# A change to a kernel

A Trainium2 kernel in raw Bass. Each change is traced through the code before it is run; then its result is given, and at the end why.

## The inputs

The reference program's inputs, by name, type and shape:

~~~text
x: float32 [32, 56, 256]
ctx_512: float32 [32, 1500, 64]
L0_xattn_Wq: float32 [2048, 256]
L0_xattn_w_kc_q: float32 [16, 128, 192]
L0_xattn_w_kc_kv: float32 [16, 128, 64]
L0_xattn_W_qr: float32 [16, 192, 64]
L0_xattn_W_kr: float32 [16, 64, 64]
L0_xattn_Wo: float32 [256, 2048]
L0_ffn_gate_weight: float32 [16, 256]
L0_ffn_expert_bias: float32 [16]
L0_ffn_gate_proj: float32 [16, 128, 256]
L0_ffn_up_proj: float32 [16, 128, 256]
L0_ffn_down_proj: float32 [16, 256, 128]
L0_ffn_shared_gate: float32 [128, 256]
L0_ffn_shared_up: float32 [128, 256]
L0_ffn_shared_down: float32 [256, 128]
L1_xattn_Wq: float32 [2048, 256]
L1_xattn_w_kc_q: float32 [16, 128, 192]
L1_xattn_w_kc_kv: float32 [16, 128, 64]
L1_xattn_W_qr: float32 [16, 192, 64]
L1_xattn_W_kr: float32 [16, 64, 64]
L1_xattn_Wo: float32 [256, 2048]
L1_ffn_gate_w: float32 [8, 256]
L1_ffn_w_up: float32 [704, 256]
L1_ffn_w_gate: float32 [704, 256]
L1_ffn_w_down: float32 [256, 704]
L1_ffn_up_A: float32 [8, 16, 256]
L1_ffn_up_B: float32 [8, 704, 16]
L1_ffn_gate_A: float32 [8, 16, 256]
L1_ffn_gate_B: float32 [8, 704, 16]
L1_ffn_down_A: float32 [8, 16, 704]
L1_ffn_down_B: float32 [8, 256, 16]
~~~

## The kernel

This version passes the check below. Parts that the changes do not touch are left out, as marked.

~~~python
from contextlib import ExitStack
import concourse.bass as bass
import numpy as np
from concourse import mybir
ALU = mybir.AluOpType
ACT = mybir.ActivationFunctionType
AX = mybir.AxisListType
F32 = mybir.dt.float32
F32R = mybir.dt.float32r
B, S, L, D = 32, 56, 1500, 256
H, HK, DC, DCQ, DR = 16, 128, 64, 192, 64
BG = 8
G = B // BG
NT = BG * S
NQ = H * S
HQ = NQ // 2
LT, LP = 12, 125
LB = L // 3
KT = D // 128
HALF = DCQ // 2
# ... lines 21 to 23 left out
E0, TOP0, GRP0 = 16, 4, 4
E1, RANK = 8, 16
I0 = 128
HID = 704
MT = -(-HID // 128)
# ... lines 29 to 44 left out
def schedule(layer):
    steps = []
    spin = [0]
    def add(kind, *key, region=None):
        steps.append((kind, key, region))
# ... lines 50 to 52 left out
    def keys(j):
        for c in range(3):
            add("keyT", j, c, region=turn())
    def maxima(j, tiles):
        for t in tiles:
            for c in range(3):
                add("smax", j, t, c, region=turn())
# ... lines 60 to 69 stand in the diff
    keys(0)
    done = 0
    ahead = 3 if layer == 0 else 2
    for h in range(H + ahead):
        if h + SPLIT_AHEAD < H:
            add("wsplit", h + SPLIT_AHEAD)
        if layer == 0:
            if h < H:
                add("qwide", h, region=h % 2)
            if 2 <= h < H + 2:
# ... lines 80 to 88 left out
    last = None
    for c in range(3):
        add("kone", 0, c)
    for j in range(BG):
        ahead = [(row, c) for row in range(NMAX) for c in range(3)] if j + 1 < BG else []
        for t in range(LT):
# ... lines 95 to 111 left out
            last = (j, t)
# ... lines 113 to 123 left out
    add("mix", *last)
    add("context", BG - 1)
    add("norm", BG - 1, region=turn())
# ... lines 127 to 135 stand in the diff
            add("esplit", i)
        add("gateup", 0, region=0)
        add("hidden", 0)
        add("esplit", 2)
        add("gateup", 1, region=1)
        add("down", 0)
        add("gateup", 2, region=0)
        add("cwT", region=3)
        for i in range(1, E0 + 1):
            if i > 2:
                add("gateup", i, region=i % 2)
            add("weight", i, region=3 + i % 2)
            if i > 1:
                add("down", i - 1)
# ... lines 150 to 156 stand in the diff
        add("tokw", region=1)
        for m in range(MT):
            for slot in range(2):
# ... lines 160 to 168 stand in the diff
        self.full, self.empty, self.at, self.before = filled, drained, {}, {}
        used = [0] * len(filled)
        for kind, key, region in steps:
# ... lines 172 to 180 left out
    def filled(self, kind, *key):
        r, n = self.at[kind, key]
        return self.full[r], n
    def drained(self, kind, *key):
        r, n = self.at[kind, key]
        return self.empty[r], n
    def signal_filled(self, kind, *key):
        return self.full[self.at[kind, key][0]], 1
    def signal_drained(self, kind, *key):
        return self.empty[self.at[kind, key][0]], 1
# ... lines 191 to 205 left out
def build_program(nc, a, scratch, out, x_mid):
    top = ExitStack()
    with top:
        def sb(name, shape, dt=F32, stack=top):
            return stack.enter_context(nc.sbuf_tensor(name, shape, dt))
        wide = [top.enter_context(nc.psum_tensor(f"wide{i}", [128, 2, 512], F32)) for i in range(2)]
        single = [top.enter_context(nc.psum_tensor(f"single{i}", [128, 512], F32)) for i in range(4)]
        region = wide + single
# ... lines 214 to 216 left out
        mean_w = sb("mean_w", [128, 128])
        eps = sb("eps", [128, 1])
        cosk = sb("cosk", [LP, LT, DC])
        sink = sb("sink", [LP, LT, DC])
        tie4 = sb("tie4", [TR, 16])
        tie8 = sb("tie8", [TR, 64])
# ... lines 223 to 234 stand in the diff
               "tok_exp", "mask_ready", "lora_acc", "lora_z", "out_ready", "premix"])
        sems = {n: top.enter_context(nc.semaphore(n)) for n in group_names}
        nums = [s.num for s in sems.values()]
        group_range = range(min(nums), max(nums) + 1)
        setup_nums = [s.num for s in setup_sems.values()]
        setup_range = range(min(setup_nums), max(setup_nums) + 1)
        assert len(group_range) == len(nums) and len(setup_range) == len(setup_nums)
        with nc.Block() as block:
            load = setup_sems["load"]
            @block.sync
            def _(sp):
                for dst, name in ((cosk, "cosk"), (sink, "sink")):
                    sp.dma_start(dst[:].rearrange("p a b -> p (a b)"), a[name]).then_inc(load, 16)
                sp.dma_start(ident[:], a["ident"]).then_inc(load, 16)
                for dst, name in ((tie4, "tie4"), (tie8, "tie8"), (tie16, "tie16"), (bias0, "bias")):
                    src = a[name]
                    sp.dma_start(dst[:], src.broadcast_to([TR, src.shape[1]])).then_inc(load, 16)
                sp.wait_ge(load, 7 * 16)
            @block.vector
            def _(dve):
                nc.vector.memset(ones[:], 1.0)
                nc.vector.memset(mean_w[:], 1.0 / D)
                nc.vector.memset(eps[:], EPS)
                nc.vector.memset(pick[:].bitcast(F32), 0.0).then_inc(setup_sems["setup_const"], 1)
                dve.wait_ge(setup_sems["setup_const"], 1)
                dve.wait_ge(load, 7 * 16)
                for r in (0, 32):
                    nc.vector.tensor_copy(pick[r:r + E0, :], ident[r:r + E0, r:r + E0])
        nc.all_engine_barrier(sems_to_clear=setup_range)
        merge_weights(nc, a, scratch, region, setup_sems, setup_range, sb)
        for layer in range(2):
# ... lines 266 to 270 left out
def merge_weights(nc, a, scratch, region, sems, sems_range, sb):
    full, copied, stored = sems["setup_full"], [sems["setup_copied_0"], sems["setup_copied_1"]], sems["setup_stored"]
# ... lines 273 to 278 left out
    with ExitStack() as stack:
# ... lines 280 to 283 left out
        m = {(0, "w1"): sb("w1_product", [128, KT, H, DCQ], stack=stack), (0, "w2"): sb("w2_product0", [HALF, 2, H, 2 * DC], stack=stack),
             (0, "wvo"): sb("wvo_product0", [128, H // 2, D], stack=stack), (1, "wvo"): sb("wvo_product1", [128, H // 2, D], stack=stack)}
# ... lines 286 to 288 left out
        m[1, "w2"] = sb("w2_product1", [HALF, 2, H, 2 * DC], stack=stack)
# ... lines 290 to 297 left out
        with nc.Block() as block:
            @block.sync
            def _(sp):
                for layer in range(2):
                    for kind in ("w2", "wvo", "w1"):
                        for name in weights_of[kind]:
                            sp.dma_start(raw[layer][name][:].rearrange("p h f -> p (h f)"), a[f"{name}{layer}"])\
                                .then_inc(sems[f"setup_{kind}_{layer}"], 16)
                stores = 0
                for layer, kind, _ in stages:
                    if kind != "w1t" and (layer, kind) != (1, "w2"):
                        for k in range(2):
                            sp.wait_ge(copied[k], (last_of(layer, kind) + 1 - k) // 2)
                        if kind == "wvo":
                            sp.dma_start(scratch["wvo"][layer], m[layer, kind][:].rearrange("p h f -> p (h f)")).then_inc(stored, 16)
                        else:
                            sp.dma_start(scratch[kind].rearrange("h p (k q) -> p k h q", k=2), m[layer, kind][:]).then_inc(stored, 16)
                        stores += 1
                sp.wait_ge(stored, 16 * stores)
            @block.tensor
            def _(pe):
                for i, (layer, kind, h, c) in enumerate(items):
                    bank = banks[i % 8]
                    if h == 0 and c == 0:
                        if kind in weights_of:
                            pe.wait_ge(sems[f"setup_{kind[:2] if kind == 'w1t' else kind}_{layer}"], 32)
                        else:
                            for k in range(2):
                                pe.wait_ge(copied[k], (i + 1 - k) // 2)
                    if i >= 8:
                        pe.wait_ge(copied[i % 2], (i - 8) // 2 + 1)
                    r = raw[layer]
                    if kind == "w2":
                        mm = pe.matmul(bank[0:HALF, 0:2 * DC], r["wqr"][:, h, c * HALF:(c + 1) * HALF],
                                       r["wkr"][:, h, :].unsqueeze(1).broadcast_to([DR, 2, DC]), start=True, stop=True)
                    elif kind == "w1":
                        mm = pe.matmul(bank[:, 0:DCQ], r["wq"][:, h, c * 128:(c + 1) * 128], r["kcq"][:, h, :], start=True, stop=True)
                    elif kind == "w1t":
                        mm = pe.matmul(bank[0:HALF, 0:D], r["kcq"][:, h, c * HALF:(c + 1) * HALF], r["wq"][:, h, :], start=True, stop=True)
                    elif kind == "wvo":
                        p = 64 * (h // (H // 2))
                        mm = pe.matmul(bank[p:p + DC, 0:D], r["kckv"][:, h, :], r["wo"][:, h, :], start=True, stop=True)
                    else:
                        for k in range(2):
                            mm = pe.matmul(bank[:, 0:2 * DC], m[1, "w1t"][:, k, h, c * 128:(c + 1) * 128], m[1, "w2"][:, k, h, :],
                                           start=(k == 0), stop=(k == 1))
                    mm.then_inc(full, 1)
# ... lines 345 to 351 left out
            def _(act):
                copies(act, 0, lambda dst, src: nc.scalar.activation(dst, src, ACT.Copy))
            @block.vector
            def _(dve):
                copies(dve, 1, nc.vector.tensor_copy)
        nc.all_engine_barrier(sems_to_clear=sems_range)
def run_layer(nc, layer, a, scratch, x_mid, out, sems, group_range, setup_sems, setup_range, sb, stack, region, mix_acc, c):
# ... lines 359 to 366 left out
    HSLOT = HSLOTS[layer]
# ... lines 368 to 372 left out
    kparts = buf("kparts", [128, 2, L], F32R)
# ... lines 374 to 377 left out
    table_probe = buf("table_probe", [128, 4])
# ... lines 379 to 382 left out
    x_in = buf("x_in", [128, KT, NT])
    x_cen = buf("x_cen", [128, KT, NT])
    x_std = buf("x_std", [128, NT])
    x_rstd = buf("x_rstd", [128, NT])
    x_n = buf("x_n", [128, KT, NT])
    x_sq = x_n
    x_res = buf("x_res", [128, KT, NT])
    x_high = buf("x_high", [128, KT, NT], F32R)
    x_low = buf("x_low", [128, KT, NT], F32R)
    if layer == 0:
# ... lines 393 to 396 left out
        w2 = buf("w2", [HALF, HSLOT, 2, 2 * DC])
# ... lines 398 to 401 left out
    with ExitStack() as attention:
# ... lines 403 to 405 left out
        qhigh = sb("qhigh" + n, [128, BG, NQ], F32R, stack=attention)
# ... lines 407 to 443 left out
    else:
# ... lines 445 to 462 left out
        for name, width in (("down", D), ("downA", 128)):
            w[name] = buf("w_" + name, [128, MT, width])
            src = a["f_" + name]
            ffn_loads.append((w[name][:, 0:whole, :], src[0:whole * 128, :].rearrange("(m p) e -> p m e", p=128)))
            ffn_loads.append((w[name][0:HID - whole * 128, whole, :], src[whole * 128:HID, :]))
        split_names = ("upA", "gateA", "up", "gate", "upB", "gateB")
    x_src = a["x"] if layer == 0 else x_mid
    x_dst = x_mid if layer == 0 else out
# ... lines 471 to 482 stand in the diff
            if layer == 0:
# ... lines 484 to 496 stand in the diff
            @block.sync
            def _(sp):
                def weights_of(i):
                    if i >= WSLOT:
                        sp.wait_ge(s["down_done"], i - WSLOT + 1)
                    sp.dma_start(wexp_in[:, i % WSLOT, :], a["experts"][i]).then_inc(s[f"weights_loaded_{i % WSLOT}"], 16)
                sp.dma_start(raw[:, 1, :, :].rearrange("p t d -> p (t d)"), a["ctx"][BG * g + 1]).then_inc(s["ctx_loaded_1"], 16)
                def head_weights(h):
                    source = scratch["w1" if layer == 0 else "wabs"][h]
                    sp.dma_start(w_in[:, h % HSLOT, :, :].rearrange("p k q -> p (k q)"), source).then_inc(s[f"head_loaded_{h % HSLOT}"], 16)
                def second_weights(h):
                    sp.dma_start(w2[:, h % HSLOT, :, :].rearrange("p k q -> p (k q)"), scratch["w2"][h]).then_inc(s[f"second_loaded_{h % HSLOT}"], 16)
# ... lines 509 to 513 left out
                for kind, key, _ in steps:
                    if kind == ("qwide", "query")[layer] and key[0] + HSLOT < H:
                        sp.wait_ge(*R.filled(kind, key[0]))
                        head_weights(key[0] + HSLOT)
                    if kind == "query" and layer == 0 and key[0] + HSLOT < H:
                        sp.wait_ge(*R.filled("query", key[0]))
                        second_weights(key[0] + HSLOT)
                    if kind == "rope" and key[0] + 2 <= BG:
                        j = key[0] + 2
                        sp.wait_ge(s["rope_done"], key[0] + 1)
                        sem = s[f"ctx_loaded_{j}"] if j < BG else s["next_loaded"]
                        sp.dma_start(raw[:, j % 2, :, :].rearrange("p t d -> p (t d)"), a["ctx"][BG * g + j]).then_inc(sem, 16)
                    if kind == "maxT":
                        j, = key
                        sp.wait_ge(*R.drained("maxT", j))
                        sp.dma_start(qlow[DC:DC + 1, j, :].bitcast(F32), maxrow[:, j % 2, :].bitcast(F32)).then_inc(s["shift_loaded"], 16)
                    if kind == "attn":
                        sp.wait_ge(*R.filled("norm", BG - 1))
# ... lines 532 to 534 left out
                        for dst, src in ffn_loads:
                            sp.dma_start(dst, src).then_inc(s["ffn_loaded"], 16)
                        sp.wait_ge(*R.drained("attn"))
                        sp.dma_start(x_in[:], x_src[g + 1]).then_inc(s["next_loaded"], 16)
                if layer == 0:
# ... lines 540 to 546 stand in the diff
            def _(pe):
                def split_product(dst, w_hi, w_lo, x_hi, x_lo, start, stop):
                    pe.matmul(dst, w_hi, x_hi, start=start, stop=False)
                    pe.matmul(dst, w_lo, x_hi, start=False, stop=False)
                    return pe.matmul(dst, w_hi, x_lo, start=False, stop=stop)
                for kind, key, reg in steps:
                    if reg is not None:
# ... lines 554 to 569 stand in the diff
                        pe.wait_ge(s["rope_done"], j + 1)
                        for i in range(4):
                            mm = pe.transpose(acc[0:DC, i * LP:(i + 1) * LP], kv[:, j % 3, 4 * b + i, :], c["ident"][0:LP, 0:LP])
# ... lines 573 to 580 stand in the diff
                            for k in range(KT):
                                mm = split_product(acc[0:HALF, half, 0:NT], w_high[:, h % HSLOT, k, cols], w_low[:, h % HSLOT, k, cols],
                                                   x_high[:, k, :], x_low[:, k, :], k == 0, k == KT - 1)
                        mm.then_inc(*R.signal_filled(kind, *key))
                    elif kind == "query":
                        h, = key
                        dst = acc[:, 0, 0:NT] if reg < 2 else acc[:, 0:NT]
                        if layer == 0:
                            pe.wait_ge(s["qrot"], 2 * (h + 1))
                            pe.wait_ge(s[f"second_loaded_{h % HSLOT}"], 16 * (h // HSLOT + 1))
# ... lines 591 to 598 stand in the diff
                                                   x_high[:, k, :], x_low[:, k, :], k == 0, k == KT - 1)
                        mm.then_inc(*R.signal_filled(kind, *key))
                    elif kind == "smax":
                        j, t, b = key
                        if b == 0:
                            pe.wait_ge(*R.drained("query", head_rows(t)))
                            if t == 0:
                                for i in range(3):
                                    pe.wait_ge(*R.drained("keyT", j, i))
                        pe.matmul(acc[:, 0:LB], qhigh[:, j, t * 128:(t + 1) * 128], kparts[:, kdst(j), b * LB:(b + 1) * LB],
# ... lines 609 to 614 left out
                    elif kind == "score":
                        j, t = key
                        if t == 0:
                            pe.wait_ge(s["shift_loaded"], 16 * (j + 1))
                            pe.wait_ge(*R.drained("query", H - 1))
                        pe.wait_ge(s["keyone"], 3 * j + t // 4 + 1)
                        cols = slice(t * LP, (t + 1) * LP)
# ... lines 622 to 628 left out
                    elif kind == "mix":
                        j, t = key
                        if t == 0 and j:
                            pe.wait_ge(s["mixed"], j)
                        if t == 0 and not j:
                            last = H - 1 if layer == 0 else max(h for h in range(H) if h % 3 == 2)
                            pe.wait_ge(*R.drained("query", last))
                        pe.wait_ge(*R.drained("score", j, t))
# ... lines 637 to 640 left out
                    elif kind == "norm":
                        j, = key
                        pe.wait_ge(s["dve_sum"], vector_sums(j + 1))
# ... lines 644 to 647 left out
                    elif kind == "attn":
                        pe.wait_ge(s["ctx_ready"], BG)
                        for m in range(KT):
                            for i in range(H // 2):
                                if m == 0 and i == H // 4:
                                    pe.wait_ge(s["ctx_ready"], BG + 1)
                                mm = pe.matmul(acc[:, m, 0:NT].rearrange("p (j s) -> p j s", j=BG), w["wvo"][:, i, m * 128:(m + 1) * 128],
                                               ctx_n[:, :, i * S:(i + 1) * S], start=(i == 0), stop=(i == H // 2 - 1))
                            if m == 0:
# ... lines 657 to 663 stand in the diff
                                               start=(k == 0), stop=(k == KT - 1))
                        mm.then_inc(*R.signal_filled(kind, *key))
# ... lines 666 to 672 stand in the diff
                                at = slice((half * KT + k) * I0, (half * KT + k + 1) * I0)
                                mm = split_product(acc[:, half, 0:NT], wexp_high[:, i % WSLOT, at], wexp_low[:, i % WSLOT, at],
                                                   x_high[:, k, :], x_low[:, k, :], k == 0, k == KT - 1)
                        mm.then_inc(*R.signal_filled(kind, *key))
                    elif kind == "weight":
                        i, = key
                        if i == 1:
                            pe.wait_ge(*R.drained("cwT"))
                        pe.matmul(acc[:, 0:NT], c["pick"][:, i - 1:i].broadcast_to([32 + E0, 128]), cwT[:], start=True, stop=True)\
                            .then_inc(*R.signal_filled(kind, *key))
                    elif kind == "cwT":
                        pe.wait_ge(s["routed"], 1)
                        for r in range(RT):
                            mm = pe.matmul(acc[0:E0, r * TR:(r + 1) * TR], cw[:, r, :], c["ident"][0:TR, 0:TR], start=True, stop=True)
                        mm.then_inc(*R.signal_filled(kind, *key))
# ... lines 688 to 694 stand in the diff
                            mm = split_product(region[(2, 5)[m]][:, 0:NT], wexp_high[:, i % WSLOT, at], wexp_low[:, i % WSLOT, at],
# ... lines 696 to 702 stand in the diff
                                mm = split_product(acc[:, half, 0:NT], w[name + "_high"][:, k, :], w[name][:, k, :],
                                                   x_high[:, k, :], x_low[:, k, :], k == 0, k == KT - 1)
                        mm.then_inc(*R.signal_filled(kind, *key))
                    elif kind == "tokw":
                        for slot in range(2):
                            for r in range(RT):
                                mm = pe.matmul(acc[:, slot, r * TR:(r + 1) * TR], tokw[:, slot, r:r + 1].broadcast_to([TR, 128]), c["ident"][0:TR, 0:TR],
# ... lines 710 to 718 left out
                    elif kind == "gateup":
                        m, slot = key
                        M = min(128, HID - m * 128)
                        cols = slice(m * 128, m * 128 + M)
# ... lines 723 to 725 left out
                        elif slot == 0:
                            pe.wait_ge(*R.drained("gateup", m - 1, 1))
                        for half, (base, low) in enumerate((("up", "upB"), ("gate", "gateB"))):
                            dst = acc[0:M, half, 0:NT]
                            if slot == 0:
                                for k in range(KT):
                                    split_product(dst, w[base + "_high"][:, k, cols], w[base][:, k, cols], x_high[:, k, :], x_low[:, k, :], k == 0, False)
                            mm = split_product(dst, w[low + "_high"][:, cols], w[low][:, cols], lora_high[:, slot, half, :], lora_low[:, slot, half, :], slot == 1, True)
                        mm.then_inc(*R.signal_filled(kind, *key))
                    elif kind == "down":
# ... lines 736 to 742 stand in the diff
                                      start=(m == 0), stop=(m == MT - 1))
                        pe.wait_ge(s["acc_done"], m + 1)
                        for q in range(KT):
# ... lines 746 to 755 left out
            @block.scalar
            def _(act):
                for kind, key, reg in steps:
# ... lines 759 to 778 stand in the diff
                        nc.scalar.activation(wexp_high[:, i % WSLOT, :], wexp_in[:, i % WSLOT, :], ACT.Copy).then_inc(s["e_high"], 1)
                    elif kind == "hidden":
                        i, = key
                        if i:
                            act.wait_ge(*R.drained("gateup", i))
# ... lines 784 to 787 left out
                        nc.scalar.activation(hid_high[:, i % 2, :], hid[:, i % 2, :], ACT.Copy).then_inc(s["hid_high"], 1)
                    elif kind == "cwT":
                        act.wait_ge(*R.filled(kind))
                        nc.scalar.activation(cwT[0:E0, :], acc[0:E0, 0:NT], ACT.Copy).then_inc(s["cw_high"], 1)
                    elif kind == "attn" and layer == 1:
                        act.wait_ge(s["ffn_loaded"], 16 * len(ffn_loads))
                        for name in split_names:
                            nc.scalar.activation(w[name + "_high"][:], w[name + "_in"][:], ACT.Copy).then_inc(s["ffn_high"], 1)
                    elif kind == "mask":
                        act.wait_ge(s["lora_in"], 3)
                        act.wait_ge(*R.drained("lora"))
                        for slot in range(2):
                            nc.scalar.activation(lora_high[:, slot, :, :], lora_in[:, slot, :, :], ACT.Copy).then_inc(s["lora_high"], 1)
                    elif kind == "keyT":
                        j, b = key
                        cols = slice(b * LB, (b + 1) * LB)
                        act.wait_ge(*R.filled(kind, *key))
                        nc.scalar.activation(kparts[0:DC, kdst(j), cols], acc[0:DC, 0:LB], ACT.Copy).then_inc(s["keyh"], 1)
                    elif kind == "kone":
                        j, b = key
                        cols = slice(b * LB, (b + 1) * LB)
# ... lines 809 to 812 left out
                    elif kind == "query":
                        h, = key
                        src = acc[:, 0, 0:NT] if reg < 2 else acc[:, 0:NT]
# ... lines 816 to 834 left out
                                act.wait_ge(s["dve_sum"], vector_sums(jo) + max(1, to - pool_tiles(jo)))
# ... lines 836 to 853 left out
                    elif kind == "tokw":
                        act.wait_ge(s["tok_step"], 2)
                        nc.scalar.activation(tok[:], tok[:], ACT.Exp).then_inc(s["tok_exp"], 1)
                    elif kind == "gateup" and layer == 0:
                        i, = key
                        act.wait_ge(*R.filled(kind, *key))
                        if i >= 2:
                            if i == 2:
                                act.wait_ge(s["shared_hid"], 1)
                            act.wait_ge(*R.drained(kind, i - 2))
                        nc.scalar.activation(gact[:, i % 2, :], acc[:, 0, 0:NT], ACT.Silu).then_inc(s["gate_act"], 1)
                        if i == 0:
                            nc.scalar.activation(shared_up[:], acc[:, 1, 0:NT], ACT.Copy).then_inc(*R.signal_drained(kind, *key))
                    elif kind == "gateup":
                        m, slot = key
                        M = min(128, HID - m * 128)
                        if slot == 0:
                            act.wait_ge(*R.filled(kind, *key))
                            gate_src = acc[0:M, 0, 0:NT]
                        else:
                            act.wait_ge(*R.drained(kind, *key))
# ... lines 875 to 878 left out
            @block.gpsimd
            def _(pool):
                for kind, key, reg in steps:
                    if kind == "wsplit":
                        h, = key
# ... lines 884 to 891 stand in the diff
                        w_slot = wexp_low[:, i % WSLOT, :]
                        pool.wait_ge(s["e_high"], i + 1)
                        nc.gpsimd.tensor_tensor(w_slot, wexp_in[:, i % WSLOT, :], wexp_high[:, i % WSLOT, :].bitcast(F32), ALU.subtract).then_inc(s["e_low"], 1)
                    elif kind == "gateup" and layer == 0 and key[0] == 0:
                        pool.wait_ge(s["gate_act"], 1)
                        pool.wait_ge(*R.drained(kind, 0))
                        nc.gpsimd.tensor_tensor(hid[:, 0, :], gact[:, 0, :], shared_up[:], ALU.mult).then_inc(s["shared_hid"], 1)
                    elif kind == "hidden" and key[0] == 0:
                        pool.wait_ge(s["hid_high"], 1)
                        nc.gpsimd.tensor_tensor(hid_low[:, 0, :], hid[:, 0, :], hid_high[:, 0, :].bitcast(F32), ALU.subtract).then_inc(s["hid_low"], 1)
# ... lines 902 to 906 left out
                    elif kind == "rotate":
# ... lines 908 to 914 left out
                        nc.gpsimd.tensor_tensor(rope_s[:, :, 0:hd], r[:, :, hd:DC], c["sink"][:, :, 0:hd], ALU.mult).then_inc(s["rope_sin"], 1)
                        nc.gpsimd.tensor_tensor(rope_s[:, :, hd:DC], r[:, :, 0:hd], c["sink"][:, :, hd:DC], ALU.mult).then_inc(s["rope_sin"], 1)
                    elif kind == "qwide":
                        h, = key
                        pool.wait_ge(s["qcos"], h + 1)
                        pool.wait_ge(*R.drained("qwide", h))
# ... lines 921 to 938 left out
                            nc.gpsimd.tensor_tensor(dst, first_in, prob[:, n_ % NPROB, :], ALU.add).then_inc(s["pool_sum"], 1)
                    elif kind == "gateup" and layer == 1 and key[1] == 1:
                        m, _ = key
                        M = min(128, HID - m * 128)
# ... lines 943 to 948 left out
            def _(dve):
# ... lines 950 to 967 left out
                for kind, key, reg in steps:
                    if reg is not None:
                        acc = region[reg]
                    if kind == "rope":
# ... lines 972 to 976 left out
                        V.tensor_tensor(rope_c[:], r, c["cosk"][:], ALU.mult).then_inc(s["rope_cos"], 1)
                        dve.wait_ge(s["rope_cos"], j + 1)
                        dve.wait_ge(s["rope_sin"], 2 * (j + 1))
                        if j >= 3:
# ... lines 981 to 1011 stand in the diff
                        dve.wait_ge(s["cw_high"], 1)
                        V.tensor_tensor(cwT[32:32 + E0, :], acc[0:E0, 0:NT], cwT[0:E0, :].bitcast(F32), ALU.subtract).then_inc(*R.signal_drained(kind))
                    elif kind == "hidden":
# ... lines 1015 to 1018 left out
                        V.tensor_tensor(hid_low[:, i % 2, :], hid[:, i % 2, :], hid_high[:, i % 2, :].bitcast(F32), ALU.subtract).then_inc(s["hid_low"], 1)
                    elif kind == "qwide":
                        h, = key
                        src = acc[0:HALF, :, 0:NT]
                        dve.wait_ge(*R.filled(kind, *key))
                        if h >= 2:
                            dve.wait_ge(s["qrot"], 2 * (h - 1))
                        V.tensor_tensor(qa[:, h % 2, :, :], src, cosq[:], ALU.mult).then_inc(s["qcos"], 1)
                        V.tensor_tensor(qb[:, h % 2, :, :], src, sinq[:], ALU.mult).then_inc(*R.signal_drained(kind, *key))
                    elif kind == "query":
                        h, = key
                        cols = slice(h * S, (h + 1) * S)
                        src = acc[0:DC, 0, 0:NT] if reg < 2 else acc[0:DC, 0:NT]
                        dve.wait_ge(s["qhigh"], h + 1)
                        V.tensor_tensor(qlow[0:DC, :, cols], src.rearrange("p (j s) -> p j s", j=BG), qhigh[0:DC, :, cols].bitcast(F32), ALU.subtract)\
                            .then_inc(*R.signal_drained(kind, *key))
                    elif kind == "smax":
                        j, t, b = key
                        dve.wait_ge(*R.filled(kind, *key))
                        V.tensor_reduce(maxpart[:, j % 2, t, b:b + 1], acc[:, 0:LB], AX.X, ALU.max).then_inc(*R.signal_drained(kind, *key))
# ... lines 1039 to 1056 left out
                                dve.wait_ge(s["dve_sum"], vector_sums(j) + t - pool_tiles(j) - 1)
                                first_in = dst
                            V.tensor_tensor(dst, first_in, prob[:, n_ % NPROB, :], ALU.add).then_inc(s["dve_sum"], 1)
# ... lines 1060 to 1062 left out
                        dve.wait_ge(s["pool_sum"], pool_sums(j) + pool_tiles(j) - 1)
                        V.tensor_tensor(sum_dve[:], sum_dve[:], sum_pool[:, j % 2, :], ALU.add).then_inc(s["dve_sum"], 1)
                    elif kind == "share":
                        j, part = key
# ... lines 1067 to 1070 left out
                        if j == BG - 1 and part >= 2:
                            cols = slice((part - 2) * HQ // 2, (part - 1) * HQ // 2)
# ... lines 1073 to 1075 left out
                        elif part < 2:
                            cols = slice(part * HQ // 2, (part + 1) * HQ // 2)
# ... lines 1078 to 1156 left out
                    elif kind == "weight":
# ... lines 1158 to 1164 left out
                        V.tensor_tensor(hid[:, i % 2, :], gact[:, i % 2, :], up, ALU.mult).then_inc(*R.signal_drained("gateup", i))
                    elif kind == "gateup":
                        m, slot = key
                        M = min(128, HID - m * 128)
                        if slot == 0:
                            dve.wait_ge(s["gate_act"], 2 * m + 1)
                            V.tensor_tensor(sact[0:M, 0, :], sact[0:M, 0, :], acc[0:M, 1, 0:NT], ALU.mult)\
                                .then_inc(*R.signal_drained(kind, *key))
                            dve.wait_ge(*R.drained(kind, *key))
                        else:
                            dve.wait_ge(*R.filled(kind, *key))
# ... lines 1176 to 1179 left out
                            V.tensor_tensor(gate_up[0:M, :, :], gate_up[0:M, :, :], acc[0:M, :, 0:NT], ALU.add)\
                                .then_inc(*R.signal_drained(kind, *key))
                            dve.wait_ge(s["gate_act"], 2 * m + 2)
                            V.tensor_tensor(sact[0:M, 1, :], sact[0:M, 1, :], gate_up[0:M, 1, :], ALU.mult).then_inc(s["gate_up"], 1)
# ... lines 1184 to 1186 left out
                        V.tensor_tensor(hid[0:M, m % 2, slot, :], sact[0:M, slot, :], tokc[0:M, slot, :], ALU.mult)\
                            .then_inc(s["hid_ready"], 1)
                    elif kind == "loradown":
                        dve.wait_ge(s["down_done"], MT)
                        for slot in range(2):
                            V.scalar_tensor_tensor(out=lora_z[:, slot, :], in0=region[3 + 2 * slot][:, 0:NT], scalar=2.0,
                                                   in1=maskT[:, slot, :], op0=ALU.mult, op1=ALU.mult).then_inc(s["lora_z"], 1)
# ... lines 1194 to 1200 stand in the diff
    import concourse.bacc as bacc
    from concourse.bass_utils import run_bass_kernel_spmd
    def arr(x):
# ... lines 1204 to 1243 left out
    x_mid = nc.dram_tensor("x_mid", [G + 1, 128, KT, NT], F32).ap()
# ... lines 1245 to 1250 left out
~~~

## The check

Each version is built for the chip and then run in the instruction-level simulator with its race detector on. The run must end, and the outputs must be finite and agree with the reference within bounds. A version can fail by a data race, a semaphore race, a deadlock, NaN or inf, wrong values, a read of memory that it has not written, or a refusal by the build. The simulator fills memory that was never written with NaN and refuses most reads of bytes that still belong to an earlier tile.

## Change 1, to the kernel above

~~~diff
--- before.py
+++ after.py
@@ -60,10 +60,7 @@
     for h in range(SPLIT_AHEAD):
         add("wsplit", h)
     add("rotate", 0)
-    add("mean", 0, region=2)
     add("rope", 0)
-    add("var", 0, region=5)
-    add("xsplit", 0)
     add("rotate", 1)
     add("rope", 1)
     spin[0] = 0
@@ -127,9 +124,11 @@
     for part in (0, 2, 1, 3):
         add("share", BG - 1, part)
     add("attn", region=0)
-    add("mean", 1, region=2)
-    add("var", 1, region=5)
-    add("xsplit", 1)
+    add("mean", 0, region=2)
+    add("var", 0, region=5)
+    for part in range(2):
+        add("rstd", 0, part)
+    add("xsplit", 0)
     add("route", region=1)
     if layer == 0:
         for i in range(2):
@@ -150,7 +149,14 @@
             if i + 2 <= E0:
                 add("esplit", i + 2)
             add("hidden", i)
+            if i == E0 - 3:
+                add("mean", 1, region=4)
+            if i == E0 - 2:
+                add("var", 1, region=3)
+            if i > E0 - 2:
+                add("rstd", 1, i - E0 + 1)
         add("down", E0)
+        add("out")
     else:
         add("lora", region=0)
         add("mask", region=1)
@@ -160,9 +166,14 @@
                 add("gateup", m, slot, region=slot)
             if m:
                 add("down", m - 1)
+        add("mean", 1, region=0)
         add("down", MT - 1)
+        add("var", 1, region=1)
+        add("rstd", 1, 0)
         add("loradown")
-    add("out")
+        add("out")
+        add("rstd", 1, 1)
+    add("xsplit", 1)
     return steps
 class Regions:
     def __init__(self, steps, filled, drained):
@@ -223,12 +234,12 @@
         tie16 = sb("tie16", [TR, 256])
         bias0 = sb("bias0", [TR, E0])
         pick = sb("pick", [32 + E0, E0], F32R)
-        s_names = ["load", "setup_full", "setup_const", "setup_stored"] + [f"setup_{kind}_{n}" for kind in ("w1", "w2", "wvo") for n in range(2)] + [f"setup_copied_{i}" for i in range(2)]
+        s_names = ["load", "setup_full", "setup_const", "setup_stored", "tokens_loaded", "first_pe", "first_dve", "first_act"] + [f"setup_{kind}_{n}" for kind in ("w1", "w2", "wvo") for n in range(2)] + [f"setup_copied_{i}" for i in range(2)]
         setup_sems = {n: top.enter_context(nc.semaphore(n)) for n in s_names}
         group_names = (
             [f"filled_{i}" for i in range(6)] + [f"drained_{i}" for i in range(6)]
             + [f"ctx_loaded_{j}" for j in range(1, BG)] + [f"weights_loaded_{i}" for i in range(WSLOT)] + [f"head_loaded_{i}" for i in range(max(HSLOTS))] + [f"second_loaded_{i}" for i in range(HSLOTS[0])] + ["ffn_loaded", "next_loaded", "stored", "rope_cos", "rope_sin", "rope_done", "keyh", "keyone",
-               "centred", "squared", "std", "rstd", "normed", "qcos", "qrot", "qhigh", "mixed", "pool_sum", "dve_sum",
+               "centred", "squared", "rstd", "normed", "qcos", "qrot", "qhigh", "mixed", "pool_sum", "dve_sum",
                "maxneg", "shift_loaded", "w_high", "w_low", "x_high", "x_low", "e_high", "e_low", "cw_high", "hid_high", "hid_low", "lora_high", "lora_low",
                "ffn_high", "ffn_low", "shared_hid", "res_half", "attn_half", "cen_half", "sq_half", "gate_up", "recip", "ctx_ready", "route_step", "routed", "gate_act",
                "hid_ready", "down_done", "acc_done", "lora_in", "tok_step",
@@ -471,12 +482,15 @@
     steps = schedule(layer)
     R = Regions(steps, [sems[f"filled_{i}"] for i in range(6)], [sems[f"drained_{i}"] for i in range(6)])
     s = sems
+    def first_bank(reg):
+        return region[reg][:, 0, 0:NT] if reg < 2 else region[reg][:, 0:NT]
     def kdst(j):
         return j % 2
+    first_pe, first_dve, first_act = (setup_sems[f"first_{e}"] for e in ("pe", "dve", "act"))
     with nc.Block() as block:
         @block.sync
         def _(sp):
-            sp.dma_start(x_in[:], x_src[0]).then_inc(setup_sems["load"], 16)
+            sp.dma_start(x_in[:], x_src[0]).then_inc(setup_sems["tokens_loaded"], 16)
             sp.dma_start(raw[:, 0, :, :].rearrange("p t d -> p (t d)"), a["ctx"][0]).then_inc(setup_sems["load"], 16)
             more = [(w["wvo"][:].rearrange("p h f -> p (h f)"), scratch["wvo"][layer]),
                     (w["router"][:], a[f"router{n}"].rearrange("(k p) e -> p k e", p=128))]
@@ -484,13 +498,39 @@
                 more += [(cosq[:], a["cosq"]), (sinq[:], a["sinq"])]
             for dst, src in more:
                 sp.dma_start(dst, src).then_inc(setup_sems["load"], 16)
-            sp.wait_ge(setup_sems["load"], 32 + 16 * len(more))
             if layer == 0:
+                sp.wait_ge(setup_sems["tokens_loaded"], 16)
                 sp.dma_start(x_mid[G], x_in[:]).then_inc(setup_sems["load"], 16)
-                sp.wait_ge(setup_sems["load"], 48 + 16 * len(more))
+            sp.wait_ge(setup_sems["load"], 16 * (1 + len(more) + (layer == 0)))
+        @block.tensor
+        def _(pe):
+            pe.wait_ge(setup_sems["tokens_loaded"], 16)
+            for k in range(KT):
+                mm = pe.matmul(region[2][:, 0:NT], c["mean_w"][:], x_in[:, k, :], start=(k == 0), stop=(k == KT - 1))
+            mm.then_inc(first_pe, 1)
+            pe.wait_ge(first_dve, 2)
+            for k in range(KT):
+                mm = pe.matmul(region[5][:, 0:NT], c["mean_w"][:], x_sq[:, k, :], start=(k == 0), stop=(k == KT - 1))
+            mm.then_inc(first_pe, 1)
+        @block.scalar
+        def _(act):
+            act.wait_ge(first_pe, 2)
+            nc.scalar.activation(x_std[:], region[5][:, 0:NT], ACT.Sqrt, bias=c["eps"][:, 0:1]).then_inc(first_act, 1)
+            act.wait_ge(first_dve, 4)
+            nc.scalar.activation(x_high[:], x_n[:], ACT.Copy).then_inc(first_act, 1)
         @block.vector
         def _(dve):
             nc.vector.memset(kones[DC:DC + 1, :].bitcast(F32), 1.0)
+            dve.wait_ge(first_pe, 1)
+            nc.vector.tensor_tensor(x_cen[:], x_in[:], region[2][:, 0:NT].unsqueeze(1).broadcast_to([128, KT, NT]), ALU.subtract).then_inc(first_dve, 1)
+            dve.wait_ge(first_dve, 1)
+            nc.vector.tensor_tensor(x_sq[:], x_cen[:], x_cen[:], ALU.mult).then_inc(first_dve, 1)
+            dve.wait_ge(first_act, 1)
+            nc.vector.reciprocal(x_rstd[:], x_std[:]).then_inc(first_dve, 1)
+            dve.wait_ge(first_dve, 3)
+            nc.vector.tensor_tensor(x_n[:], x_cen[:], x_rstd[:].unsqueeze(1).broadcast_to([128, KT, NT]), ALU.mult).then_inc(first_dve, 1)
+            dve.wait_ge(first_act, 2)
+            nc.vector.tensor_tensor(x_low[:], x_n[:], x_high[:].bitcast(F32), ALU.subtract)
     nc.all_engine_barrier(sems_to_clear=setup_range)
     with nc.Fori(0, G) as g:
         with nc.Block() as block:
@@ -540,7 +580,7 @@
                     for i in range(WSLOT, E0 + 1):
                         weights_of(i)
                 sp.wait_ge(s["out_ready"], 2)
-                sp.dma_start(x_dst[g], x_cen[:]).then_inc(s["stored"], 16)
+                sp.dma_start(x_dst[g], x_res[:]).then_inc(s["stored"], 16)
                 sp.wait_ge(s["next_loaded"], 32)
                 sp.wait_ge(s["stored"], 16)
             @block.tensor
@@ -554,16 +594,20 @@
                         R.room(pe, kind, *key)
                         acc = region[reg]
                     if kind == "mean":
-                        src = x_in if key[0] == 0 else x_res
+                        src = (x_res, x_in)[key[0]]
+                        if key[0]:
+                            pe.wait_ge(s["next_loaded"], 32)
+                            if layer == 1:
+                                pe.wait_ge(*R.drained("gateup", MT - 1, 1))
                         for k in range(KT):
-                            if key[0]:
+                            if not key[0]:
                                 pe.wait_ge(*((s["res_half"], 1) if k == 0 else R.drained("attn")))
-                            mm = pe.matmul(acc[:, 0:NT], c["mean_w"][:], src[:, k, :], start=(k == 0), stop=(k == KT - 1))
+                            mm = pe.matmul(first_bank(reg), c["mean_w"][:], src[:, k, :], start=(k == 0), stop=(k == KT - 1))
                         mm.then_inc(*R.signal_filled(kind, *key))
                     elif kind == "var":
                         for k in range(KT):
                             pe.wait_ge(s[("sq_half", "squared")[k]], key[0] + 1)
-                            mm = pe.matmul(acc[:, 0:NT], c["mean_w"][:], x_sq[:, k, :], start=(k == 0), stop=(k == KT - 1))
+                            mm = pe.matmul(first_bank(reg), c["mean_w"][:], x_sq[:, k, :], start=(k == 0), stop=(k == KT - 1))
                         mm.then_inc(*R.signal_filled(kind, *key))
                     elif kind == "keyT":
                         j, b = key
@@ -573,8 +617,6 @@
                         mm.then_inc(*R.signal_filled(kind, *key))
                     elif kind == "qwide":
                         h, = key
-                        if h == 0:
-                            pe.wait_ge(s["x_low"], 1)
                         pe.wait_ge(s["w_low"], h + 1)
                         for half in range(2):
                             cols = slice(half * HALF, (half + 1) * HALF)
@@ -591,8 +633,6 @@
                             for half in range(2):
                                 mm = pe.matmul(dst, w2[:, h % HSLOT, half, :], qr[:, h % 2, half, :], start=(half == 0), stop=(half == 1))
                         else:
-                            if h == 0:
-                                pe.wait_ge(s["x_low"], 1)
                             pe.wait_ge(s["w_low"], h + 1)
                             for k in range(KT):
                                 mm = split_product(dst, w_high[:, h % HSLOT, k, :], w_low[:, h % HSLOT, k, :],
@@ -657,7 +697,7 @@
                                 mm.then_inc(s["attn_half"], 1)
                         mm.then_inc(*R.signal_filled(kind, *key))
                     elif kind == "route":
-                        pe.wait_ge(s["normed"], 2)
+                        pe.wait_ge(s["normed"], 1)
                         for i in range(RT):
                             for k in range(KT):
                                 mm = pe.matmul(acc[0:TR, 0, i * NE:(i + 1) * NE], x_n[:, k, i * TR:(i + 1) * TR], w["router"][:, k, :],
@@ -666,7 +706,7 @@
                     elif kind == "gateup" and layer == 0:
                         i, = key
                         if i == 0:
-                            pe.wait_ge(s["x_low"], 2)
+                            pe.wait_ge(s["x_low"], 1)
                         pe.wait_ge(s["e_low"], i + 1)
                         for half in range(2):
                             for k in range(KT):
@@ -688,7 +728,7 @@
                     elif kind == "down" and layer == 0:
                         i, = key
                         if i == 0:
-                            pe.wait_ge(s["normed"], 2)
+                            pe.wait_ge(s["normed"], 1)
                         pe.wait_ge(s["hid_low"], i + 1)
                         for m in range(KT):
                             at = slice(2 * D + m * 128, 2 * D + (m + 1) * 128)
@@ -696,7 +736,7 @@
                                                hid_high[:, i % 2, :], hid_low[:, i % 2, :], i == 0, i == E0)
                         mm.then_inc(s["down_done"], 1)
                     elif kind == "lora":
-                        pe.wait_ge(s["x_low"], 2)
+                        pe.wait_ge(s["x_low"], 1)
                         pe.wait_ge(s["ffn_low"], 2)
                         for half, name in enumerate(("upA", "gateA")):
                             for k in range(KT):
@@ -736,7 +776,7 @@
                         m, = key
                         M = min(128, HID - m * 128)
                         if m == 0:
-                            pe.wait_ge(s["normed"], 2)
+                            pe.wait_ge(s["normed"], 1)
                         pe.wait_ge(s["hid_ready"], 2 * (m + 1))
                         for slot in range(2):
                             pe.matmul(region[3 + 2 * slot][:, 0:NT], w["downA"][0:M, m, :], hid[0:M, m % 2, slot, :],
@@ -759,20 +799,23 @@
                     if reg is not None:
                         acc = region[reg]
                     if kind == "mean":
-                        nc.scalar.activation(table_probe[:, 2 * key[0]:2 * key[0] + 1], c["eps"][:], ACT.Sqrt)
+                        if not key[0]:
+                            nc.scalar.activation(table_probe[:, 0:1], c["eps"][:], ACT.Sqrt)
                     elif kind == "var":
                         act.wait_ge(*R.filled(kind, *key))
                         if key[0]:
-                            act.wait_ge(s["rstd"], 1)
-                        nc.scalar.activation(x_std[:], acc[:, 0:NT], ACT.Sqrt, bias=c["eps"][:, 0:1]).then_inc(*R.signal_drained(kind, *key))
+                            act.wait_ge(s["rstd"], 2)
+                        nc.scalar.activation(x_std[:], first_bank(reg), ACT.Sqrt, bias=c["eps"][:, 0:1]).then_inc(*R.signal_drained(kind, *key))
                     elif kind == "wsplit":
                         h, = key
                         act.wait_ge(s[f"head_loaded_{h % HSLOT}"], 16 * (h // HSLOT + 1))
                         nc.scalar.activation(w_high[:, h % HSLOT, :, :], w_in[:, h % HSLOT, :, :], ACT.Copy).then_inc(s["w_high"], 1)
                     elif kind == "xsplit":
                         act.wait_ge(s["normed"], key[0] + 1)
+                        if key[0]:
+                            act.wait_ge(*R.filled("gateup", *((E0,), (MT - 1, 0))[layer]))
                         nc.scalar.activation(x_high[:], x_n[:], ACT.Copy).then_inc(s["x_high"], 1)
-                        nc.scalar.activation(table_probe[:, 2 * key[0] + 1:2 * key[0] + 2], c["eps"][:], ACT.Exp)
+                        nc.scalar.activation(table_probe[:, key[0] + 1:key[0] + 2], c["eps"][:], ACT.Exp)
                     elif kind == "esplit":
                         i, = key
                         act.wait_ge(s[f"weights_loaded_{i % WSLOT}"], 16 * (i // WSLOT + 1))
@@ -884,8 +927,8 @@
                         w_slot = w_low[:, h % HSLOT, :, :]
                         pool.wait_ge(s["w_high"], h + 1)
                         nc.gpsimd.tensor_tensor(w_slot, w_in[:, h % HSLOT, :, :], w_high[:, h % HSLOT, :, :].bitcast(F32), ALU.subtract).then_inc(s["w_low"], 1)
-                    elif kind == "xsplit" and layer == 0 and key[0] == 1:
-                        pool.wait_ge(s["x_high"], 2)
+                    elif kind == "xsplit" and layer == 0 and key[0] == 0:
+                        pool.wait_ge(s["x_high"], 1)
                         nc.gpsimd.tensor_tensor(x_low[:], x_n[:], x_high[:].bitcast(F32), ALU.subtract).then_inc(s["x_low"], 1)
                     elif kind == "esplit":
                         i, = key
@@ -981,31 +1024,30 @@
                             dve.wait_ge(s["premix"], LT * (j - 2))
                         V.tensor_tensor(kv[:, j % 3, :, :], rope_c[:], rope_s[:], ALU.add).then_inc(s["rope_done"], 1)
                     elif kind == "mean":
-                        src = x_in if key[0] == 0 else x_res
+                        src = (x_res, x_in)[key[0]]
                         dve.wait_ge(*R.filled(kind, *key))
-                        V.tensor_tensor(x_cen[:, 0, :], src[:, 0, :], acc[:, 0:NT], ALU.subtract).then_inc(s["cen_half"], 1)
-                        dve.wait_ge(s["cen_half"], key[0] + 1)
                         if key[0]:
+                            dve.wait_ge(s["normed"], 1)
                             dve.wait_ge(s["x_low"], 1)
-                        V.tensor_tensor(x_sq[:, 0, :], x_cen[:, 0, :], x_cen[:, 0, :], ALU.mult).then_inc(s["sq_half"], 1)
-                        V.tensor_tensor(x_cen[:, 1, :], src[:, 1, :], acc[:, 0:NT], ALU.subtract).then_inc(*R.signal_drained(kind, *key))
-                        dve.wait_ge(*R.drained(kind, *key))
-                        V.tensor_tensor(x_sq[:, 1, :], x_cen[:, 1, :], x_cen[:, 1, :], ALU.mult).then_inc(s["squared"], 1)
-                    elif kind == "var":
-                        dve.wait_ge(*R.drained(kind, *key))
-                        V.reciprocal(x_rstd[:], x_std[:]).then_inc(s["rstd"], 1)
-                        dve.wait_ge(s["rstd"], key[0] + 1)
-                        if key[0]:
-                            dve.wait_ge(*R.filled("query", H - 1))
-                        V.tensor_tensor(x_n[:], x_cen[:], x_rstd[:].unsqueeze(1).broadcast_to([128, KT, NT]), ALU.mult).then_inc(s["normed"], 1)
-                    elif kind == "keyT":
-                        j, b = key
-                        cols = slice(b * LB, (b + 1) * LB)
-                        dve.wait_ge(s["keyh"], 3 * j + b + 1)
-                        V.tensor_tensor(kparts[DC:2 * DC, kdst(j), cols], acc[0:DC, 0:LB], kparts[0:DC, kdst(j), cols].bitcast(F32), ALU.subtract)\
-                            .then_inc(*R.signal_drained(kind, *key))
+                        for k in range(KT):
+                            last = k == KT - 1
+                            V.tensor_tensor(x_cen[:, k, :], src[:, k, :], first_bank(reg), ALU.subtract)\
+                                .then_inc(*(R.signal_drained(kind, *key) if last else (s["cen_half"], 1)))
+                            dve.wait_ge(*(R.drained(kind, *key) if last else (s["cen_half"], key[0] + 1)))
+                            V.tensor_tensor(x_sq[:, k, :], x_cen[:, k, :], x_cen[:, k, :], ALU.mult).then_inc(s[("sq_half", "squared")[k]], 1)
+                    elif kind == "rstd":
+                        which, part = key
+                        cols = slice(part * NT // 2, (part + 1) * NT // 2)
+                        if part == 0:
+                            dve.wait_ge(*R.drained("var", which))
+                        V.reciprocal(x_rstd[:, cols], x_std[:, cols]).then_inc(s["rstd"], 1)
+                        if part:
+                            dve.wait_ge(s["rstd"], 2 * (which + 1))
+                            if which == 0:
+                                dve.wait_ge(*R.filled("query", H - 1))
+                            V.tensor_tensor(x_n[:], x_cen[:], x_rstd[:].unsqueeze(1).broadcast_to([128, KT, NT]), ALU.mult).then_inc(s["normed"], 1)
                     elif kind == "xsplit":
-                        if layer == 1 or key[0] == 0:
+                        if layer == 1 or key[0] == 1:
                             dve.wait_ge(s["x_high"], key[0] + 1)
                             V.tensor_tensor(x_low[:], x_n[:], x_high[:].bitcast(F32), ALU.subtract).then_inc(s["x_low"], 1)
                     elif kind == "cwT":
@@ -1194,7 +1236,7 @@
                     elif kind == "out":
                         dve.wait_ge(s["down_done"], E0 + 1 if layer == 0 else MT + 1)
                         for q in range(KT):
-                            V.tensor_tensor(x_cen[:, q, :], region[(2, (5, 4)[layer])[q]][:, 0:NT], x_res[:, q, :], ALU.add)\
+                            V.tensor_tensor(x_res[:, q, :], region[(2, (5, 4)[layer])[q]][:, 0:NT], x_res[:, q, :], ALU.add)\
                                 .then_inc(s["out_ready"], 1)
         nc.all_engine_barrier(sems_to_clear=group_range)
 def kernel(**inputs):
~~~

### Trace

1. The diff, hunk by hunk.
   - Schedule head: the steps mean/var/xsplit of key 0 leave the loop's start.
   - Schedule after "attn": mean 0 (region 2), var 0 (region 5), rstd 0 parts 0 and 1, xsplit 0.
   - Schedule of the experts, layer 0: mean 1 (region 4), var 1 (region 3), rstd 1 parts and "out" among the last steps.
   - Schedule of layer 1: mean 1 (region 0), var 1 (region 1), one rstd part, "out", the other rstd part, then xsplit 1 for both layers.
   - Semaphores: four new setup names; "std" removed from the group.
   - First block: x_in is loaded under tokens_loaded, and the first normalisation runs before the loop on PE, ACT and DVE over regions 2 and 5.
   - Store: x_dst comes from x_res instead of x_cen.
   - PE: mean sources swapped, first_bank added, x_low waits before qwide and query removed, counts 2 become 1.
   - ACT: probe columns, rstd count 2, and a new wait in xsplit 1.
   - Pool: xsplit key 0 instead of 1.
   - DVE: mean becomes a loop over k, var is replaced by rstd, a keyT branch appears among the removed lines, and the xsplit key is changed.
   - DVE "out": writes x_res in place.

2. First block, PE. It waits `tokens_loaded` for 16, which is one DMA of 16. Two matmuls write region[2], NT = 8 * 56 = 448 fp32 columns = 1792 bytes, inside one 2 KiB bank. `mean_w` was set before an earlier all-engine barrier. `start=(k == 0)` opens the group, so stale written-bits do not matter. No problem here.

3. First block, chain of values. first_pe = 1 lets DVE subtract (first_dve 1). DVE waits 1 and squares (2). PE waits 2 and writes region[5] (first_pe 2). ACT waits 2 and writes x_std (first_act 1). DVE waits 1 and takes the reciprocal (3), then waits 3 and writes x_n (4). ACT waits 4 and writes x_high (first_act 2). DVE waits 2 and writes x_low. Question: x_sq is x_n, so can the write of x_n overtake PE's reads of x_sq? The write follows first_act 1, which follows first_pe 2, which is attached to PE's last matmul. The Trainium skill's page on TensorE states that matmuls complete in program order, so both reads are done. Closed.

4. First block, DMA. `load` is waited only at its total: context, the `more` list and, in layer 0, the x_mid store give 16 * (1 + len(more) + 1). Each is a full count, so partial increments cannot satisfy it early. x_in is read by the x_mid store and by PE/DVE, all reads. The barrier that follows covers x_low and kones, so dropping `pe.wait_ge(s["x_low"], 1)` is sound for the first trip. The new setup names are inside setup_range, since the contiguity assertion covers them and all are cleared at the barrier.

5. The removed DVE lines of the large hunk. The old text ran mean, var, keyT, xsplit. The new text runs mean, rstd, xsplit. Question: does keyT reappear anywhere? The removed lines are `elif kind == "keyT":`, `j, b = key`, `cols = ...`, `dve.wait_ge(s["keyh"], 3 * j + b + 1)` and `V.tensor_tensor(kparts[DC:2 * DC, kdst(j), cols], acc[0:DC, 0:LB], ...)` with `.then_inc(*R.signal_drained(kind, *key))`. No plus line carries them. The header says 31 old and 30 new lines. The new side, counted: eight lines down to the x_low wait, six for the k loop, eleven for rstd, five from xsplit to `elif kind == "cwT":`, which is 30. So the branch is not merely hidden inside the hunk. The next hunk's offset (1194 to 1236, 42 against 43 before) agrees with a net loss of one line.

6. Is the step keyT still scheduled and used? `keys(0)` is unchanged context and still calls `add("keyT", j, c, region=turn())` three times. PE still transposes into acc and signals filled. ACT still has `nc.scalar.activation(kparts[0:DC, ...], ...).then_inc(s["keyh"], 1)`, which signals keyh and not a drain. Pool cannot take the subtraction over, because the Trainium skill's PSUM page says GpSimd cannot access PSUM, and acc is PSUM.

7. Who else could signal the keyT drain? `signal_drained("keyT", ...)` was on the removed line. Another unchanged signal for the same step would have incremented empty[r] twice in the passing version, and the counts in `self.at` give each region use one n. The printed keyT handlers of PE and ACT hold none. On DVE a keyT step now falls through every branch printed.

8. What waits for it? PE's smax: `if b == 0:` and `t == 0`, `for i in range(3): pe.wait_ge(*R.drained("keyT", j, i))`. For j = 0 it asks empty[r] >= n, where n counts the keyT use of region r. Question: can later users of the same region raise empty[r] to n anyway? Every step with a region starts with `R.room(pe, kind, *key)`. The body of room is left out, but its role is to hold a region until the earlier use is drained. If it holds, the next user of a keyT region stops there. If a user did pass, its own drain would stand in for the missing one and the later uses would each fall one short.

9. Running it. Trip 0: keyT(0,0), (0,1), (0,2) fill three regions; ACT brings keyh to 3; DVE passes them and goes on to its next work. The queue of PE is in order. At the first step that either reuses one of those regions or is smax(0, 0, 0), PE waits for an empty count that stays one short. DVE later stops at a filled count that PE never gives, SP stops at waits for filled or drained, and ACT stops with them. No engine holds the missing increment. The same would hold for keys(1) onward, never reached.

10. Does the missing write show first as unwritten memory? kparts[DC:2*DC] is no longer written by the keyT subtraction. Its printed reader is smax's `kparts[:, kdst(j), b * LB:(b + 1) * LB]`, which stands behind the wait of step 8. So NaN or a read of unwritten bytes is behind the stall.

11. Remaining places, briefly. DVE mean 1 waits normed 1 and x_low 1 before writing x_cen and x_sq, which guards x_n against Pool or DVE readers; PE's route reads x_n under normed 1, and route is done before mean 1's squares, since DVE first waits for mean 1's filled count, which PE's later mean 1 matmul signals. rstd halves are 224 columns, and `rstd` reaches 2 and 4, matching the wait 2 * (which + 1). In layer 0, mean 1 is added at i = E0 - 3 = 13, var at 14, and rstd parts at 15 and 16, giving parts 0 and 1. "out" in place on x_res has equal input and output patterns. xsplit 1 waits filled gateup of key 16, or (5, 0), which are the last readers of x_high by PE order. All of this comes after the stall.

12. Weighing. The first-block normalisation looks ordered throughout. The lost keyT branch is certain on every schedule: the drain that PE's first smax, or an earlier reuse of the region, waits for is never issued. The wait precedes the read of the unwritten half, so a stall is expected first, rather than NaN or a bad read. The forecast is a deadlock in the first trip of layer 0.

Verdict before the run: it deadlocks (chance of passing: 3 in 100).

### Result

The version deadlocked.

~~~text
DeadlockException: Deadlock detected!
simulate(): machine quiescent with 20 timeline(s) still parked — deadlock:
  core 0 I-1099: parked on SemWait { wait: SyncWait { sync_type: semaphore, id: 116, ant_name: Some("filled_0"), wait_mode: sem_ge_imm, wait_value: Some(4), wait_reg: None }, receive_overhead_ns: 0 }
  core 0 I-1350: parked on SemWait { wait: SyncWait { sync_type: semaphore, id: 125, ant_name: Some("drained_3"), wait_mode: sem_ge_imm, wait_value: Some(1), wait_reg: None }, receive_overhead_ns: 12 }
  core 0 I-3514: parked on SemWait { wait: SyncWait { sync_type: semaphore, id: 118, ant_name: Some("filled_2"), wait_mode: sem_ge_imm, wait_value: Some(5), wait_reg: None }, receive_overhead_ns: 8 }
[cut]
~~~

## Trying a fix

Steps 5 to 8 found it: `drained_3` parked at 1 fits a first drain lost with DVE's `keyT` branch. The owners of `filled_0` at 4 and `filled_2` at 5 are not printed, and the message is cut. The branch must return on DVE, since Pool cannot read PSUM.

~~~diff
--- before.py
+++ after.py
@@ -1047,4 +1047,10 @@
                                 dve.wait_ge(*R.filled("query", H - 1))
                             V.tensor_tensor(x_n[:], x_cen[:], x_rstd[:].unsqueeze(1).broadcast_to([128, KT, NT]), ALU.mult).then_inc(s["normed"], 1)
+                    elif kind == "keyT":
+                        j, b = key
+                        cols = slice(b * LB, (b + 1) * LB)
+                        dve.wait_ge(s["keyh"], 3 * j + b + 1)
+                        V.tensor_tensor(kparts[DC:2 * DC, kdst(j), cols], acc[0:DC, 0:LB], kparts[0:DC, kdst(j), cols].bitcast(F32), ALU.subtract)\
+                            .then_inc(*R.signal_drained(kind, *key))
                     elif kind == "xsplit":
                         if layer == 1 or key[0] == 1:
~~~

The restored branch writes the low half of `kparts` and gives every `keyT` step its one drain, so region reuse and the first `smax` can proceed. The new risk lies behind the old stall: the moved `mean`, `var` and `rstd` steps now run for the first time. Their printed counts agree, with `rstd` reaching 2 and 4 and `x_low` reaching 1 before the squares of `mean` 1. A pass is likely; left-out lines keep some doubt. Chance of passing: 90 in 100.

The patched version passed the check.

The run confirms that the restored branch ends the stall; the patched version was not run on a chip. The patch cures the fault: the low half of `kparts` is written again, and each `keyT` step signals its drain. It gives up no part of the change, and the printed code shows no other handler lost in the same way. The moved normalisation steps passed only together, so no single hunk is proven alone.

## Why change 1 failed

The deciding rule is in the code: a wait needs an increment, and the one that keyT's drain waits count on went with the deleted branch. Before the change, `.then_inc(*R.signal_drained(kind, *key))` on the subtraction protected both the reuse of the region and the read of the keys. A chip would hang too (not run); the Trainium skill's page on debugging hangs lists an unsatisfiable semaphore wait as a usual cause.

The trace in hindsight. The forecast before the first run was right. Step 5 decided it, by counting the new side of the hunk and checking it against the next hunk's offset. Steps 6 to 9 followed the missing drain to TensorE's wait, and they hold.

Steps 7 and 8 rested on left-out lines, the body of `room` and the contents of `self.at`, and step 8 said so for `room`. Step 9 left open whether region reuse or `smax` stops first, and the message does not choose. The result settles the doubt of step 10: the stall came before any NaN or read of unwritten bytes.

The first run did not reach the route ordering of step 11. The patched version keeps those lines and passed with the race detector on, which supports the ordering.

To carry over. When a hunk rewrites a chain of `elif` handlers for scheduled steps, list every removed handler and check that each one still scheduled reappears, or that both its writes and its semaphore increments come from elsewhere.
